# A change to a kernel

A Trainium2 kernel in raw Bass. Each change is traced through the code before it is run; then its result is given, and at the end why.

## The inputs

The reference program's inputs, by name, type and shape:

~~~text
L0_attn_x: float32 [16, 256, 128]
L0_attn_W_qkv: float32 [128, 384]
L0_attn_ln_gamma: float32 [8]
L0_attn_ln_beta: float32 [8]
L0_attn_W_proj: float32 [128, 128]
L0_attn_b_proj: float32 [128]
L0_ffn_Win: float32 [128, 64]
L0_ffn_bin_: float32 [64]
L0_ffn_W1: float32 [64, 16]
L0_ffn_b1: float32 [64, 16]
L0_ffn_W2: float32 [64, 16]
L0_ffn_b2: float32 [64]
L0_ffn_Wout: float32 [64, 128]
L0_ffn_bout: float32 [128]
L1_attn_Wq: float32 [128, 128]
L1_attn_bq: float32 [128]
L1_attn_Wk: float32 [128, 128]
L1_attn_bk: float32 [128]
L1_attn_Wv: float32 [128, 128]
L1_attn_bv: float32 [128]
L1_attn_Wo: float32 [128, 128]
L1_attn_bo: float32 [128]
L1_ffn_gamma: float32 [128]
L1_ffn_beta: float32 [128]
L1_ffn_w_q: float32 [2048, 128]
L1_ffn_keys: float32 [8, 32, 2, 128]
L1_ffn_key_in: float32 [1024, 128]
L1_ffn_key_out: float32 [1024, 128]
~~~

## The kernel

This version passes the check below. Parts that the changes do not touch are left out, as marked.

~~~python
import concourse.bass as bass
from concourse import mybir
from contextlib import ExitStack
import numpy as np
P = 128
D = 128
BATCH, SEQ = 16, 256
T = BATCH * SEQ
NT = T // P
HEADS, HD = 16, 8
WIN = 64
GT = 4
NG = NT // GT
GW = GT * P
NP_ = NT // 2
# ... lines 16 to 18 left out
PH, NK, KD, TOPK = 8, 32, 128, 8
NE = NK * NK
# ... lines 21 to 26 left out
def build(nc, A, out):
# ... lines 28 to 31 left out
    ctx = ExitStack()
    with ctx:
        def sb(name, shape):
            return ctx.enter_context(nc.sbuf_tensor(name, shape, fp32))
        def sem(name):
            return ctx.enter_context(nc.semaphore(name))
        def sems(stage, names):
            return {n: sem(f"{stage}_{n}") for n in names.split()}
        x_sb = sb("x_sb", [P, NT, D])
        xT = sb("xT", [P, T])
        ident = sb("ident", [P, P])
        hmask = sb("hmask", [P, HEADS])
        vmask = sb("vmask", [P, 2])
        headsel = sb("headsel", [P, 8, P])
        stats = sb("stats", [P, NT, 6])
        mdiff = sb("mdiff", [P, NT])
        negmean = sb("negmean", [P, NT])
        vareps = sb("vareps", [P, NT])
        stdev = sb("stdev", [P, NT])
        rstd = sb("rstd", [P, NT])
        xn = sb("xn", [P, 2, GT, D])
        win2 = sb("win2", [P, 2, M_FF])
        bin2 = sb("bin2", [P, 1])
        w1c = sb("w1c", [P, NJ])
        b1c = sb("b1c", [P, NJ])
        b1e = sb("b1e", [P, NJ])
        w2c = sb("w2c", [P, NJ])
        b2c = sb("b2c", [M_FF, 1])
        b2r = sb("b2r", [M_FF, P])
        wout2 = sb("wout2", [P, D])
        w2o = sb("w2o", [P, JPE, D])
        bout_bc = sb("bout_bc", [P, D])
        ffn_add = sb("ffn_add", [P, D])
        wqkv = sb("wqkv", [P, 3 * D])
        wproj = sb("wproj", [P, D])
        bproj_bc = sb("bproj_bc", [P, D])
        gcol = sb("gcol", [P, 1])
        bcol = sb("bcol", [P, 1])
        gk = sb("gk", [P, HEADS])
        bk16 = sb("bk16", [P, HEADS])
        w1nat = sb("w1nat", [P, 4, D])
        w1T = sb("w1T", [P, 4, D])
        bqc = sb("bqc", [P, 1])
        bkc = sb("bkc", [P, 1])
        bq_bc = sb("bq_bc", [P, D])
        upper = sb("upper", [P, P])
        slots = sb("slots", [P, SLOTS])
        bv_bc = sb("bv_bc", [P, D])
        bo_bc = sb("bo_bc", [P, D])
        weff = sb("weff", [P, 2 * PH * NK])
        weffk = sb("weffk", [P, 2 * NK * PH])
        kinT = sb("kinT", [P, NCH, 4, NK])
        kout = sb("kout", [P, NCH, D])
        rowsD = sb("rowsD", [P, 2, 4, NE])
        pg = sb("pg", [P, 1])
        pb_ = sb("pb_", [P, 1])
        work = sb("work", [P, 26000])
        def cut(at, *shape):
            n = int(np.prod(shape))
            v = work[:, at:at + n]
            if len(shape) == 2:
                v = v.rearrange("p (a b) -> p a b", b=shape[1])
            if len(shape) == 3:
                v = v.rearrange("p (a b c) -> p a b c", b=shape[1], c=shape[2])
            if len(shape) == 4:
                v = v.rearrange("p (a b c d) -> p a b c d", b=shape[1], c=shape[2], d=shape[3])
            return v, at + n
        bank = [ctx.enter_context(nc.psum_tensor(f"bank{i}", [P, 512], fp32)) for i in range(8)]
        s_x = sem("s_x")
        s_id = sem("s_id")
        s_wf = sem("s_wf")
        s_w = sem("s_w")
        s_out = sem("s_out")
        s_go = sem("s_go")
        s_set = sem("s_set")
        s_setp = sem("s_setp")
        s_ps = sem("s_ps")
        pr = sems("pr", "stat aggr nm ve sd rstd xn tr ev sq")
        ff = sems("ff", "s h hs o cb x")
        L0 = sems("l0", "kM xs qk v cent sq rsum var sd rs qn qt qT kT st mx sub ex pt pe pv vb rec on ot oe y cb x")
# ... lines 112 to 119 stand in the diff
        last_x[3] = (ff["x"], 2 + 2 * NG)
        last_x[4] = (pk["x"], 1 + NT)
        last_x[5] = (L1["x"], 1 + NP_)
        last_x[6] = (pk["x"], 1 + 2 * NT)
        h_ff, o = cut(0, 2, NJ, GW)
        hsum, _ = cut(o, 2, GW)
        xs0, o = cut(0, 2, 2 * P)
        qc0, o = cut(o, 512)
        sq0, o = cut(o, 512)
        qn0, o = cut(o, 4, P)
        qT0, o = cut(o, 2, 2 * P)
        kR0, o = cut(o, 2 * P)
        kM0, o = cut(o, 2 * HEADS, 2 * P)
        E0, o = cut(o, 2, 2, 512)
        PT0, o = cut(o, 16, P)
        Vb0, o = cut(o, 2, 32, 2, 9)
        on0, o = cut(o, 2, P)
        oT0, o = cut(o, 2 * P)
        sum0, o = cut(o, 64)
        var0, o = cut(o, 64)
        sd0, o = cut(o, 64)
        rs0, o = cut(o, 64)
        mx0, o = cut(o, 4, 8)
        rec0, o = cut(o, 2, 16)
        assert o <= 20000, o
        sq1, o = cut(0, 2, SEQ)
        n2, o = cut(o, 2, SEQ)
        n2w, o = cut(o, 2, SEQ)
        m8, o = cut(o, 2, 8)
        selT, o = cut(o, 2, SEQ)
        sel, o = cut(o, 2, 2, P)
        rk, o = cut(o, 2, BATCH * HEADS)
        ones, o = cut(o, P)
        xs1, o = cut(o, SEQ)
        S1, o = cut(o, 2, 2, HEADS * SLOTS)
        Qn, o = cut(o, 2, P)
        QM1, o = cut(o, HEADS * SLOTS)
        kT1, o = cut(o, SEQ)
        Vs1, o = cut(o, 4, HEADS, HD + 1)
        E1, o = cut(o, PAIRS, SEQ)
        PT1, o = cut(o, PAIRS, 2, P)
        ST1, o = cut(o, PAIRS, SEQ)
        OSTEP = 48
        O1, o = cut(o, PAIRS, OSTEP)
        oT1, o = cut(o, 2, P)
        mx1, o = cut(o, PAIRS)
        rec1, o = cut(o, PAIRS, 2)
        assert o <= 26000, o
        NPAIR = NT // 2
        bnst, o = cut(0, 8, 6)
        bnmv, o = cut(o, 2)
        bnve, o = cut(o, 1)
        bnsd, o = cut(o, 1)
        bnrs, o = cut(o, 1)
        bna, o = cut(o, 1)
        bnb, o = cut(o, 1)
        o += o % 2
        xs5, o = cut(o, 2 * P)
        zT, o = cut(o, 2 * P)
        top8, o = cut(o, 2, 2 * PH, 8)
        cand, o = cut(o, PH, 20)
        c8, o = cut(o, PH, 8)
        cz, o = cut(o, PH, 8)
        eq1, o = cut(o, 2 * PH)
        guard, o = cut(o, PH)
        negT, o = cut(o, 2, PH)
        zsum, o = cut(o, PH)
        rz, o = cut(o, 2, PH)
        xmask, o = cut(o, NK, PH)
        xrest, o = cut(o, NK, PH)
        rows5, o = cut(o, 2, 4, 512)
        rowsT, o = cut(o, 2, 2, NE)
        G5, o = cut(o, 2, 2 * P, NCH)
        cg, o = cut(o, 2, NE)
        assert o <= 20000, o
        FAR = 1e15
        SPREAD = 60.0
        def keyed(q):
            return bank[1][:, q * 256:(q + 1) * 256].rearrange("p (k h) -> p k h", h=PH)
        def twice(kh):
            return kh.unsqueeze(3).to_broadcast([P, NK, PH, 2])
        def best2(par, q):
            return top8[:, par, q * PH:(q + 1) * PH, 0:2].unsqueeze(1).to_broadcast([P, NK, PH, 2])
        def rowblock(par, b):
            return rows5[:, par, b, :].rearrange("p (k h r) -> p k h r", h=PH, r=2)
        keysn, o = cut(20000, 4, P)
        keysT, o = cut(o, 512)
        wqn, o = cut(o, 16, P)
        kinn, o = cut(o, NCH, P)
        block = ctx.enter_context(nc.Block())
        NWF, NW = 14, 28
        SET_W2O = 3 + JPE
        SET_FFN = SET_W2O + 2
        SET_W1T = SET_FFN + 3
        SET_KEYS = SET_W1T + 1
        SET_ALL = SET_KEYS + 4
        @block.sync
        def _(sp):
            xv = A["L0_attn_x"].rearrange("b (c p) d -> p (b c) d", p=P)
            def load_ffn(dst, src):
                sp.dma_start(dst, src).then_inc(s_wf, 16)
            def load(dst, src):
                sp.dma_start(dst, src).then_inc(s_w, 16)
            for g in range(NG):
                sp.dma_start(x_sb[:, g * GT:(g + 1) * GT, :], xv[:, g * GT:(g + 1) * GT, :]).then_inc(s_x, 16)
            sp.dma_start(ident[:, :], A["c_ident"]).then_inc(s_id, 16)
            for r in range(2):
                half = slice(r * M_FF, (r + 1) * M_FF)
                load_ffn(win2[:, r, :], A["L0_ffn_Win"])
                load_ffn(bin2[half, :], A["L0_ffn_bin_"].rearrange("(m o) -> m o", o=1))
                load_ffn(w1c[half, :], A["L0_ffn_W1"].rearrange("m (r j) -> r m j", r=2)[r])
                load_ffn(b1c[half, :], A["L0_ffn_b1"].rearrange("m (r j) -> r m j", r=2)[r])
                load_ffn(w2c[half, :], A["L0_ffn_W2"].rearrange("m (r j) -> r m j", r=2)[r])
                load_ffn(wout2[half, :], A["L0_ffn_Wout"])
            load_ffn(b2c[:, :], A["L0_ffn_b2"].rearrange("(m o) -> m o", o=1))
            load_ffn(bout_bc[:, :], A["L0_ffn_bout"].rearrange("(o d) -> o d", o=1).to_broadcast([P, D]))
            for dst, name in ((bproj_bc, "L0_attn_b_proj"), (bq_bc, "L1_attn_bq"), (bv_bc, "L1_attn_bv"),
                              (bo_bc, "L1_attn_bo")):
                load(dst[:, :], A[name].rearrange("(o d) -> o d", o=1).to_broadcast([P, D]))
            load(hmask[:, :], A["c_hmask"])
            load(upper[:, :], A["c_upper"])
            load(slots[:, :], A["c_slots"].rearrange("(o d) -> o d", o=1).to_broadcast([P, SLOTS]))
            load(vmask[:, :], A["c_vmask"])
            load(headsel[:, :, :], A["c_headsel"])
            load(wqkv[:, :], A["L0_attn_W_qkv"])
            load(wproj[:, :], A["L0_attn_W_proj"])
            for dst, name in ((gcol, "L0_attn_ln_gamma"), (bcol, "L0_attn_ln_beta")):
                load(dst[:, :], A[name].rearrange("(o d e) -> o d e", o=1, e=1).to_broadcast([HEADS, HD, 1]))
            for i, name in enumerate(("Wq", "Wk", "Wv", "Wo")):
                load(w1nat[:, i, :], A[f"L1_attn_{name}"])
            load(bqc[:, :], A["L1_attn_bq"].rearrange("(m o) -> m o", o=1))
            load(bkc[:, :], A["L1_attn_bk"].rearrange("(m o) -> m o", o=1))
            load(pg[:, :], A["L1_ffn_gamma"].rearrange("(m o) -> m o", o=1))
            load(pb_[:, :], A["L1_ffn_beta"].rearrange("(m o) -> m o", o=1))
            load(keysn, A["L1_ffn_keys"].rearrange("h k p d -> (h k p) d").rearrange("(c q) d -> q c d", q=P))
            load(wqn, A["L1_ffn_w_q"].rearrange("(c q) d -> q c d", q=P))
            load(kinn, A["L1_ffn_key_in"].rearrange("(c q) d -> q c d", q=P))
# ... lines 257 to 267 stand in the diff
                sp.dma_start(ov[:, g * 8:(g + 1) * 8, :], x_sb[:, g * 8:(g + 1) * 8, :]).then_inc(s_out, 16)
            sp.wait_ge(s_out, 64)
        @block.gpsimd
        def _(pool):
            def add_row(row, done):
                with pool.Fori(0, NG) as g:
                    xg = x_sb[:, bass.ds(g * GT, GT), :]
                    nc.gpsimd.tensor_tensor(xg, xg, row[:, :].unsqueeze(1).to_broadcast([P, GT, D]),
                                            ALU.add).then_inc(done, 1)
            def head_keys_0(s):
                def pair(u, par):
                    pool.wait_ge(s["kT"], u + 1)
                    pool.sem_inc(s_go, 1)
                    for h in range(HEADS):
                        last = nc.gpsimd.tensor_scalar(kM0[:, HEADS * par + h, :], kR0, gk[:, h:h + 1],
                                                       bk16[:, h:h + 1], ALU.mult, ALU.add)
                    last.then_inc(s["kM"], 1)
                def slot(u, par):
                    if not (isinstance(u, int) and u < 2):
                        pool.wait_ge(s["v"], u - 1)
                    nc.gpsimd.tensor_copy(xs0[:, par, :], xT[:, bass.ds(u * SEQ, SEQ)]).then_inc(s["xs"], 1)
                slot(0, 0)
                slot(1, 1)
                pair(0, 0)
                slot(2, 0)
                with pool.Fori(0, NP_ // 2 - 2) as i:
                    pair(2 * i + 1, 1)
                    slot(2 * i + 3, 1)
                    pair(2 * i + 2, 0)
                    slot(2 * i + 4, 0)
                pair(NP_ - 3, 1)
                slot(NP_ - 1, 1)
                pair(NP_ - 2, 0)
                pair(NP_ - 1, 1)
            def values(s):
                nc.gpsimd.tensor_copy(xs1, xT[:, 0:SEQ]).then_inc(s["xs"], 1)
                with pool.Fori(1, NP_) as b:
                    pool.wait_ge(s["qv"], b)
# ... lines 306 to 323 stand in the diff
                pool.wait_ge(s["tr"], 2 + (k + 1) * NG)
                if k == 0 or k == 2:
                    pool.wait_ge(s_set, SET_FFN)
                    add_row(ffn_add, ff["cb"])
                if k == 1:
                    pool.wait_ge(s_w, 16 * NW)
                    add_row(bproj_bc, L0["cb"])
                    pool.wait_ge(s["ev"], 2 + (k + 1) * NG)
                    head_keys_0(L0)
                if k == 4:
                    add_row(bo_bc, L1["cb"])
                    pool.wait_ge(s["ev"], 2 + (k + 1) * NG)
                    values(L1)
                if k == 3 or k == 5:
                    pool.wait_ge(pr["ev"], 2 + (k + 1) * NG)
                    product_keys(pk, (k - 3) // 2)
        @block.vector
        def _(dve):
            dve.sem_inc(pk["x"], 1)
            dve.sem_inc(ff["x"], 2)
            dve.sem_inc(L0["sub"], 4)
            dve.sem_inc(L0["on"], 1)
            dve.sem_inc(L1["x"], 1)
            def setup_ffn():
                dve.wait_ge(s_wf, 16 * NWF)
                nc.vector.tensor_scalar(b1e[:, :], w1c[:, :], bin2[:, 0:1], None, ALU.mult).then_inc(s_set, 1)
                dve.wait_ge(s_set, 1)
                nc.vector.tensor_tensor(b1e[:, :], b1e[:, :], b1c[:, :], ALU.add).then_inc(s_set, 1)
                nc.vector.tensor_copy(b2r[:, :], b2c[:, 0:1].to_broadcast([M_FF, P])).then_inc(s_set, 1)
                for j in range(JPE):
                    nc.vector.tensor_scalar(w2o[:, j, :], wout2[:, :], w2c[:, j:j + 1], None,
                                            ALU.mult).then_inc(s_set, 1)
                dve.wait_ge(s_ps, 1)
                nc.vector.tensor_tensor(ffn_add[:, :], bank[0][:, 0:D], bout_bc[:, :], ALU.add).then_inc(s_set, 1)
                dve.wait_ge(s_set, SET_FFN - 1)
                nc.vector.tensor_scalar(ffn_add[:, :], ffn_add[:, :], 0.5, None, ALU.mult).then_inc(s_set, 1)
            def setup_rest():
                dve.wait_ge(s_w, 16 * NW)
                nc.vector.tensor_scalar(gk[:, :], hmask[:, :], gcol[:, 0:1], None, ALU.mult).then_inc(s_set, 1)
                nc.vector.tensor_scalar(bk16[:, :], hmask[:, :], bcol[:, 0:1], None, ALU.mult).then_inc(s_set, 1)
                dve.wait_ge(s_ps, 2)
                nc.vector.tensor_copy(w1T[:, :, :].rearrange("p a b -> p (a b)"), bank[1][:, :]).then_inc(s_set, 1)
                nc.vector.tensor_copy(keysT, bank[2][:, :]).then_inc(s_set, 1)
                for half in range(2):
                    nc.vector.tensor_copy(kinT[:, :, :, 16 * half:16 * (half + 1)].rearrange("p j c i -> p i c j"),
                                          bank[3 + half][:, :].rearrange("p (i c j) -> p i c j", c=4, j=NCH)).then_inc(s_set, 1)
                dve.wait_ge(s_ps, 3)
                nc.vector.tensor_copy(weff[:, :], bank[5][:, :]).then_inc(s_set, 1)
                nc.vector.tensor_copy(weffk[:, :].rearrange("p (q k h) -> p q h k", q=2, h=PH),
                                      bank[5][:, :].rearrange("p (q h k) -> p q h k", q=2, k=NK)).then_inc(s_set, 1)
                dve.wait_ge(s_set, SET_ALL)
            def statistics(first, count, s, updated):
                dve.wait_ge(s["x"], updated)
                dve.sem_inc(s_go, 1)
                for t in range(count):
                    nc.vector.bn_stats(stats[:, bass.ds(first + t, 1), :],
                                       x_sb[:, bass.ds(first + t, 1), :]).then_inc(pr["stat"], 1)
            def prep(k):
                s, base = pr, k * NG
                if k == 0:
                    dve.wait_ge(s_x, 16 * NG)
                    with dve.Fori(0, NT) as n:
                        nc.vector.bn_stats(stats[:, bass.ds(n, 1), :], x_sb[:, bass.ds(n, 1), :]).then_inc(s["stat"], 1)
                dve.wait_ge(s["stat"], (k + 1) * NT)
                even, odd = stats[:, :, 1], stats[:, :, 4]
                nc.vector.tensor_tensor(negmean[:, :], even, odd, ALU.add).then_inc(s["aggr"], 1)
                nc.vector.tensor_tensor(mdiff[:, :], even, odd, ALU.subtract).then_inc(s["aggr"], 1)
                nc.vector.tensor_tensor(vareps[:, :], stats[:, :, 2], stats[:, :, 5], ALU.add).then_inc(s["aggr"], 1)
                dve.wait_ge(s["aggr"], 3 * (k + 1))
                nc.vector.tensor_scalar(negmean[:, :], negmean[:, :], -0.5, None, ALU.mult).then_inc(s["nm"], 1)
                nc.vector.scalar_tensor_tensor(mdiff[:, :], mdiff[:, :], 0.25, mdiff[:, :], ALU.mult,
                                               ALU.mult).then_inc(s["sq"], 1)
                nc.vector.tensor_scalar(vareps[:, :], vareps[:, :], 1.0 / D, LN_EPS, ALU.mult,
                                        ALU.add).then_inc(s["sq"], 1)
                dve.wait_ge(s["sq"], 2 * (k + 1))
                nc.vector.tensor_tensor(vareps[:, :], vareps[:, :], mdiff[:, :], ALU.add).then_inc(s["ve"], 1)
                dve.wait_ge(s["sd"], k + 1)
                nc.vector.reciprocal(rstd[:, :], stdev[:, :]).then_inc(s["rstd"], 1)
                dve.wait_ge(s["rstd"], k + 1)
                dve.wait_ge(s["nm"], k + 1)
# ... lines 404 to 411 left out
                with dve.Fori(0, NG // 2) as i:
                    for par in range(2):
                        normalise(2 * i + par, par)
            def ffn(s, f):
                base = f * NG
                def sums(g, par):
                    if not (isinstance(g, int) and g < 2 and f == 0):
# ... lines 419 to 437 left out
                with dve.Fori(0, NG // 2 - 1) as i:
# ... lines 439 to 445 left out
            def l0(s):
# ... lines 447 to 481 left out
                def less_max(u, t):
# ... lines 483 to 487 left out
                    for hh in range(2):
# ... lines 489 to 491 left out
                        if not (isinstance(u, int) and u == 0):
# ... lines 493 to 512 left out
                def pair(u, par, back=True, one=True, two=True):
                    if back:
                        normalise(u - 1)
                    less_max(u, 1)
                    if two:
                        centre(u + 2)
                    if one:
                        values(u + 1, 1 - par)
                    if back:
                        update(u - 1)
                    if two:
                        variance(u + 2)
                    if two:
                        scale(u + 2)
                        queries(u + 2, par)
                    if one:
                        less_max(u + 1, 0)
# ... lines 530 to 539 left out
                pair(0, 0, back=False)
                with dve.Fori(0, NP_ // 2 - 2) as i:
                    pair(2 * i + 1, 1)
                    pair(2 * i + 2, 0)
                pair(NP_ - 3, 1)
                pair(NP_ - 2, 0, two=False)
                pair(NP_ - 1, 1, one=False, two=False)
                normalise(NP_ - 1)
                update(NP_ - 1)
            def l1(s):
# ... lines 550 to 583 left out
                def project(b, par):
                    dve.wait_ge(s["qv"], b + 1)
                    qv = bank[7][:, :].rearrange("p (c j d) -> p c j d", c=2, j=2)
                    nc.vector.tensor_tensor(Qn, qv[:, :, 0, :], bq_bc[:, :].unsqueeze(1).to_broadcast([P, 2, D]),
# ... lines 588 to 636 left out
                def sequence(b, par, first=False, last=False, ahead=True):
# ... lines 638 to 646 left out
                    if ahead:
# ... lines 648 to 655 left out
                with dve.Fori(0, NP_ // 2 - 2) as i:
# ... lines 657 to 659 left out
                sequence(NP_ - 2, 0, ahead=False)
                sequence(NP_ - 1, 1, last=True, ahead=False)
                update(NP_ - 1)
            def product_keys(s, f):
                base = f * NT
# ... lines 665 to 680 left out
                def front(n, par):
                    dve.wait_ge(s["sim"], base + n + 1)
                    dve.sem_inc(s_go, 1)
                    for c in range(2 * PH):
                        last = nc.vector.max(top8[:, par, c, :], bank[0][:, c * NK:(c + 1) * NK])
# ... lines 686 to 699 left out
                    nc.vector.tensor_tensor(xmask, keyed(0), x8[:, :, 1].unsqueeze(1).to_broadcast([P, NK, PH]),
                                            ALU.is_ge).then_inc(s["xm"], 1)
                    dve.wait_ge(s["cand"], base + n + 1)
                    dve.sem_inc(s_go, 1)
# ... lines 704 to 731 left out
                def rows(n, par):
# ... lines 733 to 737 left out
                    if not (f == 0 and isinstance(n, int) and n < 2):
                        dve.wait_ge(s["tok"], 2 * (base + n) - 2)
                    for q in (1, 0):
                        nc.vector.transpose(rowsT[:, par, q, :],
                                            rows5[:, par, 2 * q:2 * q + 2, :].rearrange("p b (k e) -> p k b e", e=16)
                                            ).then_inc(s["T"], 1)
                def combine(m, par, gpar):
                    dve.wait_ge(s["g"], 4 * NPAIR * f + 2 * (m - par) + 4)
                    if not (f == 0 and isinstance(m, int) and m < 2):
                        dve.wait_ge(s["y"], base + m - 1)
                    for half in range(2):
                        c = slice(half * 512, (half + 1) * 512)
                        dve.wait_ge(s["tok"], 2 * (base + m) + half + 1)
                        nc.vector.tensor_tensor(cg[:, par, c], bank[2 + half][:, :],
                                                G5[:, gpar, par * P + 64 * half:par * P + 64 * (half + 1), :]
                                                .rearrange("p t j -> p (t j)"),
                                                ALU.mult).then_inc(s["cg"], 1)
                def update(m, par):
                    dve.wait_ge(s["y"], base + m + 1)
                    xm = x_sb[:, bass.ds(m, 1), :].rearrange("p a b -> p (a b)")
                    nc.vector.scalar_tensor_tensor(xm, bank[6 + par][:, 0:D], 0.5, xm, ALU.mult,
# ... lines 759 to 761 left out
                def tile(i, par, gpar, ahead=True, back=True, done=True):
                    if ahead:
                        front(i + 1, 1 - par)
                    if back:
                        combine(i - 1, 1 - par, gpar)
                    rows(i, par)
                    if done:
                        update(i - 2, par)
                front(0, 0)
                tile(0, 0, 0, back=False, done=False)
                tile(1, 1, 0, done=False)
                with dve.Fori(0, NT // 4 - 1) as i:
                    for c in range(4):
                        tile(4 * i + 2 + c, c % 2, ((c + 1) // 2) % 2)
                tile(NT - 2, 0, 0)
                tile(NT - 1, 1, 1, ahead=False)
                combine(NT - 1, 1, 1)
                update(NT - 2, 0)
                update(NT - 1, 1)
            for k in range(STAGES):
# ... lines 782 to 792 left out
                if k in (3, 5):
                    product_keys(pk, (k - 3) // 2)
        @block.scalar
        def _(act):
            def prep(k):
# ... lines 798 to 800 left out
                with act.Fori(0, NG // 2) as i:
# ... lines 802 to 806 left out
            def ffn(s, f):
                base = f * NG
                with act.Fori(0, NG // 2) as i:
# ... lines 810 to 816 left out
            def l0(s):
# ... lines 818 to 841 left out
                def pair(u, back=True, one=True, two=True):
                    evacuate(u, 0)
                    if back:
                        outputs(u - 1)
                    exponentials(u, 1)
                    if two:
                        squares(u + 2)
                        roots(u + 2)
                    evacuate(u, 1)
                    if two:
                        keys(u + 2)
                    if one:
                        exponentials(u + 1, 0)
# ... lines 855 to 859 left out
                pair(0, back=False)
                with act.Fori(0, NP_ // 2 - 2) as i:
                    pair(2 * i + 1)
                    pair(2 * i + 2)
                pair(NP_ - 3)
                pair(NP_ - 2, two=False)
                pair(NP_ - 1, one=False, two=False)
                outputs(NP_ - 1)
            def l1(s):
                with act.Fori(0, NP_ // 2) as i:
# ... lines 870 to 903 left out
                with act.Fori(1, NP_ - 1) as b:
# ... lines 905 to 907 left out
            def product_keys(s, f):
                base = f * NT
                act.wait_ge(s["bve"], f + 1)
                nc.scalar.activation(bnsd, bnve, ACT.Sqrt).then_inc(s["bsd"], 1)
                def exponentials(n, par):
# ... lines 913 to 916 left out
                    act.sem_inc(s_go, 1)
# ... lines 918 to 922 left out
                def scale(n, par):
                    act.wait_ge(s["rz"], base + n + 1)
                    act.sem_inc(s_go, 1)
# ... lines 926 to 930 left out
                def gelu(p, gpar, u):
                    unit = 4 * (f * NPAIR + p) + u
                    act.wait_ge(s["o"], unit + 1)
                    if not (f == 0 and isinstance(p, int) and p < 2):
                        act.wait_ge(s["cg"], 4 * (f * NPAIR + p) - 4)
                    act.sem_inc(s_go, 1)
# ... lines 937 to 949 left out
                with act.Fori(0, NT // 4 - 1) as i:
                    for c in range(4):
                        turn(2 * i + 1 + c // 2, 1 - c // 2, 2 * (c % 2), 4 * i + 2 + c)
                turn(NPAIR - 1, 1, 0, NT - 2)
                turn(NPAIR - 1, 1, 2, NT - 1)
            act.sem_inc(L0["pe"], 2)
            act.sem_inc(pr["ev"], 2)
            for k in range(STAGES):
# ... lines 958 to 966 left out
                if k in (3, 5):
                    product_keys(pk, (k - 3) // 2)
        @block.tensor
        def _(pe):
            def setup_ffn():
                pe.wait_ge(s_wf, 16 * NWF)
                pe.wait_ge(s_set, 3)
                nc.tensor.matmul(bank[0][:, 0:D], b2r[:, :], wout2[0:M_FF, :], start=True,
                                 stop=True).then_inc(s_ps, 1)
                pe.wait_ge(s_set, SET_W2O)
            def turn_weights():
                pe.wait_ge(s_w, 16 * NW)
                for i in range(4):
                    c = slice(i * P, (i + 1) * P)
# ... lines 981 to 985 left out
            def fold_keys():
                pe.wait_ge(s_set, SET_KEYS)
                kv = keysT.rearrange("p (h k q) -> p q h k", h=PH, q=2)
                for q in range(2):
                    for h in range(PH):
                        c = q * PH + h
                        last = nc.tensor.matmul(bank[5][:, c * NK:(c + 1) * NK], wqn[:, c, :], kv[:, q, h, :],
# ... lines 993 to 995 left out
            def prep(k):
# ... lines 997 to 1003 left out
                with pe.Fori(0, NG // 2) as i:
# ... lines 1005 to 1013 left out
            def ffn(s, f):
# ... lines 1015 to 1018 left out
                def project_out(n, par):
# ... lines 1020 to 1022 left out
                    for t in range(GT):
                        c = slice(t * P, (t + 1) * P)
# ... lines 1025 to 1033 left out
                with pe.Fori(1, NG // 2) as i:
# ... lines 1035 to 1039 left out
            def l0(s):
                def project(u, par):
                    pe.wait_ge(s["xs"], u + 1)
                    if not (isinstance(u, int) and u == 0):
                        pe.wait_ge(s["qT"], u)
                        pe.wait_ge(s["kT"], u)
                    for t in range(2):
                        last = nc.tensor.matmul(bank[4][:, t * 2 * D:(t + 1) * 2 * D], xs0[:, par, t * P:(t + 1) * P],
                                                wqkv[:, 0:2 * D], start=True, stop=True)
                    last.then_inc(s["qk"], 1)
                def values(u, par, left):
                    pe.wait_ge(s["cent"], left)
                    for w in range(4):
                        for r in range(2):
                            last = nc.tensor.matmul(bank[4][r * WIN:(r + 1) * WIN, w * D:(w + 1) * D],
                                                    xs0[:, par, w * WIN:(w + 1) * WIN], wqkv[:, 2 * D:3 * D],
# ... lines 1056 to 1065 left out
                def scores(u, par, t):
# ... lines 1067 to 1070 left out
                    for hh in range(2):
                        for half in range(2):
                            keys = slice(t * P + half * WIN, t * P + (half + 1) * WIN)
# ... lines 1074 to 1077 left out
                def turn(u, t):
                    for hh in range(2):
                        pe.wait_ge(s["ex"], 4 * u + 2 * t + hh + 1)
                        pe.wait_ge(s["pe"], 4 * u + 2 * t + hh + 1)
                        if t == 1 and hh == 1 and not (isinstance(u, int) and u == 0):
# ... lines 1083 to 1105 left out
                def outputs(u, last=False):
# ... lines 1107 to 1109 left out
                    for t in range(2):
                        last = nc.tensor.matmul(bank[6][:, t * D:(t + 1) * D], oT0[:, t * P:(t + 1) * P],
                                                wproj[:, :], start=True, stop=True)
                    last.then_inc(s["y"], 1)
                def pair(u, par, back=True, one=True, two=True):
                    scores(u, par, 1)
                    if two:
                        project(u + 2, par)
                    turn(u, 0)
                    if back:
                        turn_outputs(u - 1)
                    if one:
                        values(u + 1, 1 - par, u + 3 if two else u + 2)
                    weigh(u, par, 0)
                    if back:
                        outputs(u - 1)
                    turn(u, 1)
                    if two:
                        turn_qk(u + 2, u + 3)
                    if one:
                        scores(u + 1, 1 - par, 0)
                    weigh(u, par, 1)
# ... lines 1132 to 1141 left out
                pair(0, 0, back=False)
                with pe.Fori(0, NP_ // 2 - 2) as i:
                    pair(2 * i + 1, 1)
                    pair(2 * i + 2, 0)
                pair(NP_ - 3, 1)
                pair(NP_ - 2, 0, two=False)
                pair(NP_ - 1, 1, one=False, two=False)
                turn_outputs(NP_ - 1, last=True)
                outputs(NP_ - 1, last=True)
            def l1(s):
                pe.wait_ge(s_set, SET_W1T)
                for half in range(2):
# ... lines 1154 to 1168 left out
                    pe.sem_inc(s["pn"], 1)
# ... lines 1170 to 1181 left out
                def project(b):
                    pe.wait_ge(s["xs"], b + 1)
                    if not (isinstance(b, int) and b < 2):
                        pe.wait_ge(s["oe"], b - 1)
                    for c in range(2):
                        last = nc.tensor.matmul(bank[7][:, 2 * D * c:2 * D * (c + 1)], xs1[:, c * P:(c + 1) * P],
# ... lines 1188 to 1225 left out
                        else:
                            pe.wait_ge(s["pe"], 4 * b + i - 1)
                        for j in range(4):
                            g, c = 2 * i + j // 2, j % 2
                            last = nc.tensor.transpose(bank[4 + i % 2][:, j * P:(j + 1) * P],
                                                       E1[:, g, c * P:(c + 1) * P], ident[:, :])
                        last.then_inc(s["pt"], 1)
                def weigh(b, par, last=False):
                    pe.wait_ge(s["pe"], 4 * b + 4)
                    pe.wait_ge(s["vb"], b + 2)
                    if last:
                        pe.wait_ge(s["oe"], b)
                    else:
                        pe.wait_ge(s["kT"], b + 2)
                    for g in range(PAIRS):
                        for c in range(2):
                            mm = nc.tensor.matmul(bank[6][:, g * 18:(g + 1) * 18], PT1[:, g, c, :],
                                                  Vs1[:, 2 * par + c, 2 * g:2 * g + 2, :], start=(c == 0),
                                                  stop=(c == 1))
                    mm.then_inc(s["pv"], 1)
                def scatter(b):
                    pe.wait_ge(s["on"], b + 1)
                    pe.wait_ge(s["sTe"], 4 * b + 4)
                    pe.wait_ge(s["x"], b + 1)
                    rows = O1.rearrange("p g k -> p (g k)")
                    for odd in range(2):
                        for c in range(4):
                            g = 2 * c + odd
                            at = OSTEP * g - 2 * HD * odd
                            last = nc.tensor.matmul(bank[7][32 * c:32 * (c + 1), 0:SEQ], rows[:, at:at + 32], ST1[:, g, :],
                                                    start=(odd == 0), stop=(odd == 1))
                    last.then_inc(s["sca"], 1)
                def outputs(b, valued):
                    pe.wait_ge(s["oe"], b + 1)
                    pe.wait_ge(s["cb"], NG)
                    pe.wait_ge(s["vb"], valued)
                    for t in range(2):
                        last = nc.tensor.matmul(bank[7][:, t * D:(t + 1) * D], oT1[:, t, :], w1T[:, 3, :],
                                                start=True, stop=True)
                    last.then_inc(s["y"], 1)
                def sequence(b, par, first=False, last=False):
                    scores(b)
                    if not first:
                        scatter(b - 1)
                    turn_slots(b, par)
                    if not last:
                        project(b + 1)
                    turn(b)
                    if not first:
                        outputs(b - 1, b + 2 if last else b + 3)
                    if not last:
                        gather(b + 1, 1 - par)
                    weigh(b, par, last)
                project(0)
                gather(0, 0, first=True)
                sequence(0, 0, first=True)
                with pe.Fori(0, NP_ // 2 - 1) as i:
                    sequence(2 * i + 1, 1)
                    sequence(2 * i + 2, 0)
                sequence(NP_ - 1, 1, last=True)
                scatter(NP_ - 1)
                outputs(NP_ - 1, NP_ + 1)
            def product_keys(s, f):
                base = f * NT
                def similarities(p, par):
                    pe.wait_ge(s["zt"], f * NPAIR + p + 1)
                    if not (f == 0 and isinstance(p, int) and p + par == 0):
                        pe.wait_ge(s["O"], 2 * (base + 2 * p + par))
                    pe.sem_inc(s_go, 1)
                    z = zT[:, par * P:(par + 1) * P]
                    nc.tensor.matmul(bank[0][:, :], z, weff[:, :], start=True, stop=True)
                    nc.tensor.matmul(bank[1][:, :], z, weffk[:, :], start=True, stop=True).then_inc(s["sim"], 1)
                def experts(p, u):
                    unit = 4 * (f * NPAIR + p) + u
                    pe.wait_ge(s["xs"], f * NPAIR + p + 1)
                    if not (f == 0 and isinstance(p, int) and p == 0 and u < 2):
                        pe.wait_ge(s["g"], unit - 1)
                    pe.sem_inc(s_go, 1)
                    for j in range(2):
                        last = nc.tensor.matmul(bank[4 + u % 2][:, j * 2 * P:(j + 1) * 2 * P],
# ... lines 1306 to 1314 stand in the diff
                        if not (f == 0 and isinstance(n, int) and n == 0):
                            pe.wait_ge(s["cg"], 2 * (base + n) - 1 + half)
                        pe.sem_inc(s_go, 1)
                        for t in range(16 * half, 16 * half + 16):
                            for k in range(4):
                                last = nc.tensor.matmul(
                                    bank[2 + half][k * NK:(k + 1) * NK, (t % 16) * NK:(t % 16 + 1) * NK],
                                    xrows[:, t, :], yrows[:, k, t, :, :], start=True, stop=True)
                        last.then_inc(s["tok"], 1)
                def outputs(m, par):
                    if not (f == 0 and isinstance(m, int) and m < 2):
                        pe.wait_ge(s["x"], base + m)
                    pe.wait_ge(s["cg"], 2 * (base + m) + 2)
                    pe.sem_inc(s_go, 1)
                    for j in range(NCH):
                        last = nc.tensor.matmul(bank[6 + par][:, 0:D],
# ... lines 1331 to 1337 stand in the diff
                        outputs(i - 1, 1 - par)
# ... lines 1339 to 1357 stand in the diff
            pe.sem_inc(L1["sq_used"], 2)
            pe.sem_inc(L0["pv"], 2)
            for k in range(STAGES):
                prep(k)
                if k == 0:
                    setup_ffn()
                if k in (0, 2):
                    ffn(ff, k // 2)
                if k == 1:
                    fold_keys()
                    l0(L0)
                if k == 4:
                    l1(L1)
                if k in (3, 5):
                    product_keys(pk, (k - 3) // 2)
_INS = ['L0_attn_x', 'L0_attn_W_qkv', 'L0_attn_ln_gamma', 'L0_attn_ln_beta', 'L0_attn_W_proj', 'L0_attn_b_proj',
        'L0_ffn_Win', 'L0_ffn_bin_', 'L0_ffn_W1', 'L0_ffn_b1', 'L0_ffn_W2', 'L0_ffn_b2', 'L0_ffn_Wout', 'L0_ffn_bout',
        'L1_attn_Wq', 'L1_attn_bq', 'L1_attn_Wk', 'L1_attn_bk', 'L1_attn_Wv', 'L1_attn_bv', 'L1_attn_Wo',
        'L1_attn_bo', 'L1_ffn_gamma', 'L1_ffn_beta', 'L1_ffn_w_q', 'L1_ffn_keys', 'L1_ffn_key_in', 'L1_ffn_key_out']
def constants():
    p = np.arange(P)
    head = p // HD
    c = {"c_ident": np.eye(P, dtype=np.float32)}
    c["c_hmask"] = (head[:, None] == np.arange(HEADS)[None]).astype(np.float32)
    c["c_vmask"] = (p[:, None] // WIN == np.arange(2)[None]).astype(np.float32)
    c["c_upper"] = (p[:, None] <= p[None]).astype(np.float32)
    rank = np.arange(SLOTS)
    c["c_slots"] = np.where(rank < TOP_U, rank, -7).astype(np.float32)
    c["c_headsel"] = (16 * np.arange(8)[None, :, None] + head[:, None, None] == p[None, None, :]).astype(np.float32)
    return c
def kernel(**inputs):
    import concourse.bacc as _bacc
    from concourse import mybir as _mybir
    from concourse.bass_utils import run_bass_kernel_spmd as _run
    nc = _bacc.Bacc("TRN2", target_bir_lowering=False, num_devices=1)
    arrays, args = {}, {}
    named = {name: np.ascontiguousarray(inputs[name]) for name in _INS}
    named.update(constants())
    for name, a in named.items():
        arrays[f"in_{name}_dram"] = a
        args[name] = nc.dram_tensor(f"in_{name}_dram", a.shape, _mybir.dt.from_np(a.dtype), kind="ExternalInput").ap()
    out = nc.dram_tensor("out_0_dram", (BATCH, SEQ, D), _mybir.dt.float32, kind="ExternalOutput").ap()
    build(nc, args, out)
    r = _run(nc, [arrays], core_ids=[0])
    return r.results[0]["out_0_dram"]
~~~

## The check

Each version is built for the chip and then run in the instruction-level simulator with its race detector on. The run must end, and the outputs must be finite and agree with the reference within bounds. A version can fail by a data race, a semaphore race, a deadlock, NaN or inf, wrong values, a read of memory that it has not written, or a refusal by the build. The simulator fills memory that was never written with NaN and refuses most reads of bytes that still belong to an earlier tile. The race detector takes semaphore waits and drains, with what follows from them, as order. Queue order serves between TensorE's matmuls and transposes, except in the row-tile case below; on another engine it does not order a compute instruction's write after an earlier compute instruction's read, whatever the distance. It also counts as data races, when nothing orders them, two engines on one PSUM bank and 32-partition quadrant, reads included; two matmuls from different row tiles of one tiling mode into one bank and quadrant; and two Pool instructions in which different Q7 cores both read or both write the same 16 partitions, the cores being counted from each operand's start partition. A wait on an engine's compute instruction covers its earlier compute instructions. Most reads of SBUF or PSUM bytes last written under another tensor's name are refused, padding included.

## Change 1, to the kernel above

~~~diff
--- before.py
+++ after.py
@@ -112,8 +112,7 @@
         L1 = sems("l1", "sq_used pq psq pn nc mr selT str sel rk rm xs S qv k Qn vb kT g QM sc mx ex sT sTe pt pe pv "
                         "rec oz on sca oe y cb x")
         pk = sems("pk", "bst bag bve bsd brs bsc xs zt sim m8 cand eq xm c8 fx xp gd nt sr cz ez z rz O E Os W T "
-                        "tok o g cg y x dz")
-        pk_dm = [sem("pk_dm0"), sem("pk_dm1")]
+                        "tok o g cg y x dz D")
         last_x = {0: (s_x, 16 * NG)}
         last_x[1] = (ff["x"], 2 + NG)
         last_x[2] = (L0["x"], NP_)
@@ -257,11 +256,6 @@
             for c in range(4):
                 load(kout[c * NK:(c + 1) * NK, :, :],
                      A["L1_ffn_key_out"].rearrange("(i c j) d -> c i j d", c=4, j=NCH)[c])
-            for n in range(2 * NT):
-                sp.wait_ge(pk["T"], 2 * n + 1)
-                for c in range(4):
-                    r = slice(c * NK, (c + 1) * NK)
-                    sp.dma_start(rowsD[r, n % 2, c, :], rowsT[r, n % 2, 1, :]).then_inc(pk_dm[n % 2], 16)
             ov = out.rearrange("b (c p) d -> p (b c) d", p=P)
             sp.wait_ge(*last_x[STAGES])
             for g in range(4):
@@ -306,18 +300,37 @@
                     nc.gpsimd.tensor_copy(xs1, xT[:, bass.ds(b * SEQ, SEQ)]).then_inc(s["xs"], 1)
             def product_keys(s, f):
                 pool.wait_ge(s["bsc"], 2 * f + 2)
+                pool.wait_ge(s["dz"], 1)
                 def pair(p):
                     nc.gpsimd.tensor_copy(xs5, xT[:, bass.ds(p * 2 * P, 2 * P)]).then_inc(s["xs"], 1)
                     pool.wait_ge(s["xs"], f * NPAIR + p + 1)
                     pool.sem_inc(s_go, 1)
                     nc.gpsimd.tensor_scalar(zT.rearrange("p (a c t) -> p a t c", a=2, c=4),
                                             xs5.rearrange("p (a t c) -> p a t c", a=2, c=4), bna[:, 0:1], bnb[:, 0:1], ALU.mult, ALU.add).then_inc(s["zt"], 1)
-                pair(0)
-                with pool.Fori(1, NPAIR) as p:
+                def spread(n, par, pairs):
+                    pool.wait_ge(s["zt"], f * NPAIR + pairs)
+                    pool.wait_ge(s["T"], 2 * (f * NT + n) + 1)
+                    for c in range(4):
+                        if not (f == 0 and isinstance(n, int) and n + c == 0):
+                            pool.wait_ge(s["D"], 4 * (f * NT + n) + c)
+                        pool.sem_inc(s_go, 1)
+                        r = slice(c * NK, (c + 1) * NK)
+                        nc.gpsimd.tensor_copy(rowsD[r, par, c, :], rowsT[r, par, 1, :]).then_inc(s["D"], 1)
+                def next_pair(p):
+                    if not (isinstance(p, int) and p == 1):
+                        pool.wait_ge(s["D"], 4 * (f * NT + 2 * p) - 8)
                     pool.wait_ge(s["o"], 4 * (f * NPAIR + p))
                     pool.wait_ge(s["sim"], 2 * (f * NPAIR + p))
                     pool.sem_inc(s_go, 1)
                     pair(p)
+                pair(0)
+                next_pair(1)
+                with pool.Fori(0, NPAIR - 2) as q:
+                    spread(2 * q, 0, q + 2)
+                    spread(2 * q + 1, 1, q + 2)
+                    next_pair(q + 2)
+                for n in range(NT - 4, NT):
+                    spread(n, n % 2, NPAIR)
             nc.gpsimd.memset(rowsD[:, :, :, :], 0.0).then_inc(pk["dz"], 1)
             for k in range(STAGES):
                 s = pr
@@ -1306,9 +1319,9 @@
                                                 kinT[:, 2 * u + j, :, :].rearrange("p c i -> p (c i)"), xs5,
                                                 start=True, stop=True)
                     last.then_inc(s["o"], 1)
-                def products(n, par, pair):
+                def products(n, par):
                     pe.wait_ge(s["T"], 2 * (base + n) + 2)
-                    pe.wait_ge(pk_dm[par], 64 * (f * NPAIR + pair) + 64)
+                    pe.wait_ge(s["D"], 4 * (base + n) + 4)
                     xrows = rowsT[:, par, 0, :].rearrange("p (k t) -> p t k", t=32)
                     yrows = rowsD[:, par, :, :].rearrange("p c (k j t) -> p k t c j", k=4, t=32)
                     for half in range(2):
@@ -1331,7 +1344,7 @@
                                                 cg[:, par, :].rearrange("p (t j) -> p j t", j=NCH)[:, j, :],
                                                 kout[:, j, :], start=(j == 0), stop=(j == NCH - 1))
                     last.then_inc(s["y"], 1)
-                def tile(i, par, pair, ahead=None, back=True):
+                def tile(i, par, ahead=None, back=True):
                     if ahead is not None:
                         similarities(ahead, par)
                     if back:
@@ -1339,19 +1352,19 @@
                     if ahead is not None:
                         experts(ahead, 2 * par)
                         experts(ahead, 2 * par + 1)
-                    products(i, par, pair)
+                    products(i, par)
                 pe.wait_ge(s["dz"], 1)
                 similarities(0, 0)
                 for u in range(4):
                     experts(0, u)
                 similarities(0, 1)
-                tile(0, 0, 0, ahead=1, back=False)
-                tile(1, 1, 0, ahead=1)
+                tile(0, 0, ahead=1, back=False)
+                tile(1, 1, ahead=1)
                 with pe.Fori(1, NPAIR - 1) as p:
-                    tile(2 * p, 0, p, ahead=p + 1)
-                    tile(2 * p + 1, 1, p, ahead=p + 1)
-                tile(NT - 2, 0, NPAIR - 1)
-                tile(NT - 1, 1, NPAIR - 1)
+                    tile(2 * p, 0, ahead=p + 1)
+                    tile(2 * p + 1, 1, ahead=p + 1)
+                tile(NT - 2, 0)
+                tile(NT - 1, 1)
                 outputs(NT - 1, 1)
             pe.sem_inc(pr["tr"], 2)
             pe.sem_inc(ff["o"], 2)
~~~

### Trace

**Step 1. Hunks in order.**
- Semaphores: `pk` gains `D`; `pk_dm0` and `pk_dm1` go.
- Sync: the 64-trip loop goes. It waited on `T` at 2n+1 and sent four DMAs per tile from `rowsT[r, n%2, 1]` to `rowsD[r, n%2, c]`.
- Pool `product_keys`: adds a wait on `dz`, a `spread` of four 32-partition `tensor_copy` instructions per tile, and `next_pair` with a wait on `D`. The pair loop is re-cut.
- PE `products`: the `pk_dm` wait becomes `D >= 4*(base+n)+4`, and the `pair` argument goes.
- PE `tile` and its calls: the `pair` argument goes and the order of work stays.

**Step 2. Operands.** `NE` is 1024, so each side of a copy is [32, 1024] fp32 in SBUF, starting at partition 0, 32, 64 or 96. A GpSimd copy there touches no PSUM. `rowsT` and `rowsD` keep their names. Source and destination share partitions, so no value crosses partitions. One semaphore replaces two.

**Step 3. Coverage.** The loop has `Fori(0, NPAIR - 2)` with NPAIR = 16, so q = 0..13.
- q=0: spread 0, spread 1, next_pair 2.
- q=6: spread 12, 13, next_pair 8.
- q=13: spread 26, 27, next_pair 15.
- The tail spreads 28..31.

That makes 32 spreads and pairs 0..15. The parities are 0 for 2q, 1 for 2q+1, and n%2 in the tail, matching `par` in `rows` and `products`. `D` reaches 128 after f=0 and 256 after f=1.

**Step 4. Does `spread` read finished data?** `rows` runs `for q in (1, 0)`, so the first transpose of tile n writes `rowsT[:, par, 1]` and lifts `T` to 2(base+n)+1. `pool.wait_ge(s["T"], 2 * (f * NT + n) + 1)` is that number: 1 at n=0, 27 at n=13, 63 at n=31, 65 at f=1, n=0. The second transpose writes `rowsT[:, par, 0]`, which is disjoint.

**Step 5. Can `spread(n)` overwrite `rowsD[par]` while products(n-2) reads it?** Pool has no direct wait on `tok`. DVE waits for `tok >= 2*(base+n)-2` before transposing tile n, and `T` comes from that transpose.
- n=2: tok 2, both halves of products(0).
- n=13: tok 24, products through 11.
- f=1, n=0: tok 62, products(30) of the first pass.
- f=1, n=1: tok 64.

For f=0 and n<2 the only earlier access is the memset, which `pool.wait_ge(s["dz"], 1)` orders. The order through DVE holds.

**Step 6. Can DVE overwrite `rowsT[par, 1]` under a Pool read?** rows(n+2) waits for tok 2(base+n)+2, thus products(n) complete. products(n) waited for `D >= 4*(base+n)+4`, thus all four copies of spread(n). The chain is Pool, PE, DVE. For the last tiles of f=0, products(31) waits for D 128, and `x` follows from it through `tok`, `cg` and `y`. The later stage is gated on that `x` before it reuses `work`.

**Step 7. PE read of `rowsD`.** products(0) needs D 4, products(31) needs 128, and f=1 products(0) needs 132. The off-block zones keep the memset zeros, since `spread` writes only `[r, par, c]`. PE also waits on `dz`.

**Step 8. Do different Q7 cores meet on the same partitions?** With cores counted from the start partition, the copy at 32 uses core 0 on partitions 32..47, where a full-width instruction uses core 2. The Trainium skill (GPSIMD reference) says consecutive Pool instructions do not act as a barrier between cores, so each transition in which different Q7 cores both read or both write the same 16 partitions needs a wait or an explicit drain.
- Full to narrow: `pool.wait_ge(s["zt"], f * NPAIR + pairs)`. At q=0 it asks 2, both pairs issued; at q=13, 15; in the tail, 16. The `zt` instruction is the last full-width one each time.
- Narrow to full: `next_pair(q+2)` waits for 4(f*32+2q+4)-8, that is 8q+8 at f=0. Spreads through 2q+1 give 4(2q+2) = 8q+8, so it is exact: 8 at q=0, 112 at q=13.
- Narrow to narrow: each copy waits for the count of all before it. The `n + c == 0` skip is never taken, as n is a loop expression there; the wait at q=0, c=0, f=0 is for 0 and passes.
- next_pair(1) has no `D` wait, but no spread of its own pass precedes it.
- spread(31) of f=0 to stage 4's `add_row`: Pool waits for `tr` of prep 4, issued by PE, which had itself waited for D 128.
- memset to spread: the `dz` wait.

**Step 9. xs5 and zT reuse.** `next_pair` keeps the `o` and `sim` waits. At p=1 they ask 4 and 2. sim(p-1) follows `zt` of pair p-1, so Pool's own read of `xs5` is also finished before the rewrite.

**Step 10. Is `D` or `T` ambiguous?** `D` is raised only by Pool, each copy waiting for the one before. `T` is raised only by DVE, as before. `s_go` is raised by several engines, but no printed line waits on it.

**Step 11. Can Pool's new order deadlock?** `zt` of pair q+2 now waits behind spread(2q+1), which needs rows(2q+1). DVE tile(2q+1) runs front(2q+2), combine(2q), rows.
- front(2q+2) needs sim(q+1, 0), thus `zt` q+2, which Pool produced before spread(2q).
- combine(2q) needs products(2q), hence spread(2q), already past.
- q=0 on PE: similarities(1,0), experts(1,0) and (1,1), then products(0) at D 4. Tile 1 runs similarities(1,1), outputs(0), experts(1,2) and (1,3), then products(1) at D 8. Next, similarities(2,0) needs zt 3 from next_pair(2), which asks D 8, o 8 and sim 4, all reached within tile 1's work.
- Middle, q=6: rows(13) needs front(14), sim(7,0) and zt 8; pair 7 came before spread(12).
- End: rows(29) needs front(30) and zt 16; pair 15 precedes spread(28). next_pair(15) needs o 60, from experts(14,3) in tile 27, ahead of products(27).

ACT's turns are partly left out. Those printed use pair n//2 at turn n, whose experts are issued a pair earlier on PE, so no edge reaches the delayed pair.

**Step 12. Removed waits.** Sync's `T` waits gated only its own DMAs; the output store still waits on `last_x[STAGES]`. The DMA semaphore increments are no longer waited on by anyone.

**Step 13. Weighing.** No fault was found. The riskiest access is the 32-partition Pool copy beside the full-width pair instructions, closed by the `zt` wait before it and `pool.wait_ge(s["D"], 4 * (f * NT + 2 * p) - 8)` after it. The reuse of `rowsD` rests on DVE's `tok` wait ahead of `T`. The forecast is a pass, with residual risk in the left-out ACT lines.

Verdict before the run: it passes the check (chance of passing: 90 in 100).

### Result

The version passed the check. It also gave the right result on a Trainium2 chip.

## Why change 1 passed

A near version failed with a data race:

~~~text
RaceCondition: Serialization hazard (Pool instruction with Q7 core 2 reading SBUF partitions 32-47 then Pool instruction with Q7 core 0 reading SBUF partitions 32-47): the earlier instruction is Pool instruction #314 and engine Pool is only synchronized with Pool instructions through #313 when the current instruction issues; two Q7 cores both reading, or both writing, the same 16 SBUF partitions at the same time can corrupt data and hang the Pool engine (seen on trn2 hardware). Make the Pool engine wait for the earlier instruction's completion before it issues the current one.
Earlier instruction:
[cut]
~~~

From that version to this one (the hunks that bear on the fault; one other is left out):

~~~diff
--- before.py
+++ after.py
@@ -307,12 +308,16 @@
                     nc.gpsimd.tensor_scalar(zT.rearrange("p (a c t) -> p a t c", a=2, c=4),
                                             xs5.rearrange("p (a t c) -> p a t c", a=2, c=4), bna[:, 0:1], bnb[:, 0:1], ALU.mult, ALU.add).then_inc(s["zt"], 1)
-                def spread(n, par):
+                def spread(n, par, pairs):
+                    pool.wait_ge(s["zt"], f * NPAIR + pairs)
                     pool.wait_ge(s["T"], 2 * (f * NT + n) + 1)
-                    pool.sem_inc(s_go, 1)
                     for c in range(4):
+                        if not (f == 0 and isinstance(n, int) and n + c == 0):
+                            pool.wait_ge(s["D"], 4 * (f * NT + n) + c)
+                        pool.sem_inc(s_go, 1)
                         r = slice(c * NK, (c + 1) * NK)
-                        last = nc.gpsimd.tensor_copy(rowsD[r, par, c, :], rowsT[r, par, 1, :])
-                    last.then_inc(s["D"], 1)
+                        nc.gpsimd.tensor_copy(rowsD[r, par, c, :], rowsT[r, par, 1, :]).then_inc(s["D"], 1)
                 def next_pair(p):
+                    if not (isinstance(p, int) and p == 1):
+                        pool.wait_ge(s["D"], 4 * (f * NT + 2 * p) - 8)
                     pool.wait_ge(s["o"], 4 * (f * NPAIR + p))
                     pool.wait_ge(s["sim"], 2 * (f * NPAIR + p))
@@ -322,9 +327,9 @@
                 next_pair(1)
                 with pool.Fori(0, NPAIR - 2) as q:
-                    spread(2 * q, 0)
-                    spread(2 * q + 1, 1)
+                    spread(2 * q, 0, q + 2)
+                    spread(2 * q + 1, 1, q + 2)
                     next_pair(q + 2)
                 for n in range(NT - 4, NT):
-                    spread(n, n % 2)
+                    spread(n, n % 2, NPAIR)
             nc.gpsimd.memset(rowsD[:, :, :, :], 0.0).then_inc(pk["dz"], 1)
             for k in range(STAGES):
@@ -1317,5 +1322,5 @@
                 def products(n, par):
                     pe.wait_ge(s["T"], 2 * (base + n) + 2)
-                    pe.wait_ge(s["D"], base + n + 1)
+                    pe.wait_ge(s["D"], 4 * (base + n) + 4)
                     xrows = rowsT[:, par, 0, :].rearrange("p (k t) -> p t k", t=32)
                     yrows = rowsD[:, par, :, :].rearrange("p c (k j t) -> p k t c j", k=4, t=32)
~~~

The delicate place is Pool mixing full-width instructions with 32-partition copies. By the settled rule, Q7 cores count from the operand's start partition. A full-width read uses core 2 on partitions 32-47, while the copy with `r` at 32 uses core 0 there. Queue order does not separate them.

The near version's message names exactly this pair, both reading. Likely, #313 is the `xs5` copy of `pair(1)`, covered by its `xs` wait. #314 is then the `tensor_scalar` reading `xs5`, and the later instruction is the c=1 copy of `spread(0, 0)`. There `spread` waited only for `T`. `T` 1 follows from `sim` of pair 0, so it says nothing about pair 1.

In the passing version `pool.wait_ge(s["zt"], f * NPAIR + pairs)` asks 2 at q=0 and closes that pair. Two more waits are new in the hunks shown:
- `pool.wait_ge(s["D"], 4 * (f * NT + n) + c)` orders each copy after the previous one.
- `pool.wait_ge(s["D"], 4 * (f * NT + 2 * p) - 8)` makes `next_pair(q + 2)` wait for 8q+8 at f=0, all copies so far.

The near run stopped at its first report, so it does not show what removing only the `D` waits would do: not run.

PE's count follows, with `4 * (base + n) + 4` covering all four copies of tile n. Reuse of `rowsD` rests on DVE's `tok` wait ahead of `T`.

The trace in hindsight. The forecast was right. Step 8 decided it: it found the core mismatch and the waits at every transition; its counts 2, 15, 16, 8 and 112 recount correctly. Step 12 is false in "The DMA semaphore increments are no longer waited on by anyone": the diff deletes `pk_dm` and the `dma_start` calls that raised it, so no such increments remain.

Step 11's ACT part rested on left-out lines of `turn`, and step 6's hand-over to the next stage rests on left-out waits; the simulator pass settles both for this schedule of waits there. The separate chip run gave the right result.

To carry over. When DMA copies become Pool copies starting at partition 32, 64 or 96, check that Pool waits for completion at every switch between full-width and narrow instructions, and between narrow ones whose cores meet on the same 16 partitions.
